# A change to a kernel

A Trainium2 kernel in Tile for eight cores. Each change is traced through the code before it is run; then its result is given, and at the end why.

## The inputs

From the reference program:

~~~python
kernel_name = 'mk_decoder_postln_d1_seqx_r4_3a990d'
~~~

The reference program's inputs, by name, type and shape, before any split over the cores:

~~~text
x: bfloat16 [4, 512, 512]
fside_BxS2xS2_0: bfloat16 [4, 512, 512]
ctx_1024: bfloat16 [4, 512, 256]
L0_attn_Wq: bfloat16 [2048, 512]
L0_attn_Wk: bfloat16 [512, 512]
L0_attn_Wv: bfloat16 [512, 512]
L0_attn_Wo: bfloat16 [512, 2048]
L0_ffn_up_weight: bfloat16 [2048, 512]
L0_ffn_down_weight: bfloat16 [512, 2048]
L0_ffn_up_scale: bfloat16 [2048]
L0_ffn_down_scale: bfloat16 [512]
L0_ffn_output_scale: bfloat16 [1]
~~~

## The kernel

This version passes the check below.

~~~python
import numpy as np
import ml_dtypes
from concourse import bass, mybir
from concourse.kernels.custom_comms.operand import DstId, remote_transfer
from concourse.libnrt import PhysicalAddress, get_dma_mask_from_physical, logical_to_physical_core_id
F32 = mybir.dt.float32
BF = mybir.dt.bfloat16
U16 = mybir.dt.uint16
I32 = mybir.dt.int32
ACT = mybir.ActivationFunctionType
ALU = mybir.AluOpType
X = mybir.AxisListType.X
ET = mybir.EngineType
B, L, D = 4, 512, 512
HD = 64
NKV = 4
NC = 8
ALPHA = 0.015
CSHIFT = 12.0
COUNT = 128 * 64
LN_EPS = 1e-5
EPS = 1e-6
MAGIC = 12582912.0
QUART = [slice(32 * k, 32 * k + 32) for k in range(4)]
GROUPS = [list(range(8))]
EARLY = {"xT", "wkT", "wvT", "wqT0", "wqT1", "tab", "mask", "wt", "kT", "kD", "qT", "fT",
         "osb", "vaug", "neg1", "madd", "oT", "woT"}
LATE = {"sS", "wsa", "xsa", "gmsg", "cmsg", "ab", "hT", "gq", "gqT", "x2", "x2b", "x2T", "fin", "cq", "cqT", "cbc", "gbc", "a_", "aq", "aqT", "xq", "xqT2"}
def input_shard_spec():
    return {
        "x": (("core_a", "core_b"), None, None),
        "fside_BxS2xS2_0": (("core_a", "core_b"), None, None),
        "ctx_1024": (("core_a", "core_b"), None, None),
        "L0_attn_Wq": ("hbm", None),
        "L0_attn_Wk": ("hbm", None),
        "L0_attn_Wv": ("hbm", None),
        "L0_attn_Wo": (None, "hbm"),
    }
def _tables():
    inv = 1.0 / 10000.0 ** (np.arange(0, HD, 2, dtype=np.float64) / HD)
    pos = np.arange(L, dtype=np.float64)
    ang = pos[None, :] * np.repeat(inv, 2)[:, None]
    cos, sin = np.cos(ang), np.sin(ang)
    cos = np.concatenate([cos, cos], 0)
    sin = np.concatenate([sin, sin], 0)
    wt = 8.0 * ALPHA * np.sqrt(np.log(pos + 1.0) / np.log(float(L)))
    wt = np.broadcast_to(wt[None, :], (128, L))
    tab = np.stack([cos, sin, wt], 1).reshape(128, 3 * L)
    k = np.arange(128)
    mask = np.where(k[:, None] <= k[None, :], 0xFFFF, 0).astype(np.uint16)
    qpos = 128 * np.arange(4)[None, :, None] + k[:, None, None]
    madd = np.where(np.arange(L)[None, None, :] <= qpos, 0.0, -3.0e38)
    rot = np.zeros((128, 128), np.float32)
    for e in range(0, 128, 2):
        rot[e + 1, e] = -1.0
        rot[e, e + 1] = 1.0
    bf = ml_dtypes.bfloat16
    one = np.concatenate([tab[:, 0:2 * L], rot], 1).astype(bf)
    return one, tab[:, 2 * L:].astype(bf), mask, madd.astype(bf)
def kernel(tc, ins, outs):
    nc = tc.nc
    x_d = ins["x"]
    out_d = outs[0]
    tab_np, wt_np, mask_np, madd_np = _tables()
    tab_d = nc.inline_tensor(tab_np, name="c_tab")
    mask_d = nc.inline_tensor(mask_np, name="c_mask")
    madd_d = nc.inline_tensor(madd_np, name="c_madd")
    wt_d = nc.inline_tensor(wt_np, name="c_wt")
    idb_d = nc.inline_tensor(np.eye(128).astype(ml_dtypes.bfloat16), name="c_idb")
    idf_d = nc.inline_tensor(np.eye(128).astype(np.float32), name="c_idf")
    pid = nc.partition_id()
    par = pid % 2
    opp = (pid + 1) % 2
    from contextlib import ExitStack
    with ExitStack() as es:
        sb = es.enter_context(tc.tile_pool(name="sb", bufs=1))
        wk = es.enter_context(tc.tile_pool(name="wk", bufs=2))
        early = ExitStack()
        ps = early.enter_context(tc.psum_pool(name="ps", bufs=1))
        at = early.enter_context(tc.tile_pool(name="at", bufs=1))
        late = {}
        def T(shape, dt, name):
            if name in EARLY or name.startswith("pt"):
                return at.tile(shape, dt, name=name)
            if name in LATE:
                return late["pool"].tile(shape, dt, name=name)
            return sb.tile(shape, dt, name=name)
        xT = T([128, 4, L], BF, "xT")
        wkT = T([128, 4, 256], BF, "wkT")
        wvT = T([128, 4, 256], BF, "wvT")
        wqT = [T([128, 4, 512], BF, f"wqT{p}") for p in range(2)]
        woT = T([128, 8, 512], BF, "woT")
        upT = T([128, 4, 2048], BF, "upT")
        dnT = T([128, 16, 512], BF, "dnT")
        tabs = T([128, 2 * L + 128], BF, "tab")
        tab = tabs[:, 0:2 * L].rearrange("p (a q) -> p a q", a=2)
        rot = tabs[:, 2 * L:2 * L + 128]
        wt = T([128, L], BF, "wt")
        mask = T([128, 128], U16, "mask")
        idb = T([128, 128], BF, "idb")
        idf = T([128, 128], F32, "idf")
        xn = T([128, 2, D], BF, "xn")
        gn = T([128, 4, D], BF, "gn")
        cn = T([128, 4, 256], BF, "cn")
        ups = T([16, 128], BF, "ups")
        dns = T([1, 513], BF, "dns")
        with tc.manual_schedule(engines={ET.SP}):
            nc.sync.dma_start_transpose(out=xT[:], in_=x_d[0])
            nc.sync.dma_start_transpose(out=wkT[:], in_=ins["L0_attn_Wk"][:, :])
            nc.sync.dma_start_transpose(out=wqT[0][:, :, 0:128], in_=ins["L0_attn_Wq"][0:128, :])
            nc.sync.dma_start(out=tabs[:], in_=tab_d[:, :])
            nc.sync.dma_start(out=wt[:], in_=wt_d[:, :])
            nc.sync.dma_start_transpose(out=wqT[0][:, :, 128:512], in_=ins["L0_attn_Wq"][128:512, :])
            nc.sync.dma_start_transpose(out=wvT[:], in_=ins["L0_attn_Wv"][:, :])
            nc.sync.dma_start(out=mask[:], in_=mask_d[:, :])
            nc.sync.dma_start_transpose(out=wqT[1][:], in_=ins["L0_attn_Wq"][512:1024, :])
            nc.sync.dma_start(out=idb[:], in_=idb_d[:, :])
            for a in range(2):
                nc.sync.dma_start_transpose(out=woT[:, 4 * a:4 * a + 4, :], in_=ins["L0_attn_Wo"][:, a * 512:(a + 1) * 512])
            g_v = ins["fside_BxS2xS2_0"][0].rearrange("(u a p) d -> a p u d", u=2, a=2)
            c_v = ins["ctx_1024"][0].rearrange("(z a p) (h f) -> z h p a f", z=2, a=2, h=2)
            for i, w in enumerate((par, opp)):
                nc.sync.dma_start(out=gn[:, 2 * i:2 * i + 2, :], in_=g_v[bass.ds(w, 1)].rearrange("o p u d -> (o p) u d"))
            for i, w in enumerate((par, opp)):
                for k, v in enumerate((par, opp)):
                    nc.sync.dma_start(out=cn[:, 2 * i:2 * i + 2, 128 * k:128 * k + 128],
                                      in_=c_v[bass.ds(w, 1), bass.ds(v, 1)].rearrange("o q p a f -> (o q p) a f"))
            nc.sync.dma_start(out=ups[:], in_=ins["L0_ffn_up_scale"].rearrange("(a p) -> a p", p=128))
            nc.sync.dma_start(out=dns[:, 0:512], in_=ins["L0_ffn_down_scale"].rearrange("(o d) -> o d", o=1))
            nc.sync.dma_start(out=dns[:, 512:513], in_=ins["L0_ffn_output_scale"].rearrange("(o d) -> o d", o=1))
            for a in range(4):
                nc.sync.dma_start_transpose(out=upT[:, :, a * 512:(a + 1) * 512], in_=ins["L0_ffn_up_weight"][a * 512:(a + 1) * 512, :])
            for a in range(4):
                nc.sync.dma_start_transpose(out=dnT[:, 4 * a:4 * a + 4, :], in_=ins["L0_ffn_down_weight"][:, a * 512:(a + 1) * 512])
            nc.sync.dma_start(
                out=xn[:], in_=x_d[0].rearrange("(c t p) d -> c p t d", c=2, t=2)[bass.ds(par, 1)].rearrange("o p t d -> (o p) t d"))
            nc.sync.dma_start(out=idf[:], in_=idf_d[:, :])
        neg1 = T([128, 128], BF, "neg1")
        wrm = T([128, 512], BF, "wrm")
        ones1 = T([1, 128], BF, "ones1")
        cbias = T([128, 1], F32, "cbias")
        mhalf = T([128, 1], F32, "mhalf")
        half = T([128, 1], F32, "half")
        vaug = T([128, 4, NKV, 65], BF, "vaug")
        NPT = 3
        pts = [T([128, 4, 2, 512], BF, f"pt{i}") for i in range(NPT)]
        kD = T([128, NKV, L], BF, "kD")
        qT = T([128, NC, L], BF, "qT")
        fT = T([128, NC, L], BF, "fT")
        osb = T([128, 4, 1024], BF, "osb")
        oT = T([128, NC, 512], BF, "oT")
        rec = T([128, NC, 4, 2], F32, "rec")
        x1 = T([128, 2, D], F32, "x1")
        x1b = T([128, 2, D], BF, "x1b")
        upf = T([128, 16], F32, "upf")
        obs = T([128, 1], F32, "obs")
        dbc = T([128, 512], F32, "dbc")
        rgc = T([128, 4], F32, "rgc")
        rcc = T([128, 2], F32, "rcc")
        good = T([128, 64], F32, "good")
        cnt = T([128, 1], F32, "cnt")
        onesf = T([128, 1], F32, "onesf")
        flag = T([1, 1], I32, "flag")
        magp = T([128, 1], F32, "magp")
        magn = T([128, 1], F32, "magn")
        psnd = T([128, 2, D], F32, "psnd")
        prcv = [T([128, D], F32, f"prcv{t}") for t in range(2)]
        recv1 = T([128, 4], F32, "recv1")
        recv2 = T([128, 2], F32, "recv2")
        grcv = T([128, 1028], U16, "grcv")
        crcv = T([128, 516], U16, "crcv")
        every = [T([128, 7, D], BF, f"every{t}") for t in range(2)]
        st = {}
        def warm(n, wm):
            for _ in range(n):
                nc.tensor.matmul(wm, lhsT=wrm[:, 0:128], rhs=wrm[:], start=True, stop=True)
        def k_mm(p):
            acc = ps.tile([128, 512], F32, name="acc", tag="acc", bufs=2)
            for b in range(4):
                nc.tensor.matmul(acc[:], lhsT=wkT[:, b, p * 128:(p + 1) * 128], rhs=xT[:, b, :], start=b == 0, stop=b == 3)
            raw = wk.tile([128, 512], BF, name="raw", tag="kraw", bufs=2)
            nc.scalar.copy(raw[:], acc[:])
            t1 = wk.tile([128, 512], BF, name="t1", tag="kt1", bufs=2)
            nc.gpsimd.tensor_tensor(out=t1[:], in0=raw[:], in1=tab[:, 0, :], op=ALU.mult)
            st["k", p] = raw, t1
        def k_rot(p):
            raw, t1 = st["k", p]
            rps = ps.tile([128, 512], F32, name="rps", tag="acc", bufs=2)
            nc.tensor.matmul(rps[:], lhsT=rot, rhs=raw[:], start=True, stop=True)
            t2 = wk.tile([128, 512], BF, name="t2", tag="t2", bufs=2)
            nc.vector.tensor_tensor(out=t2[:], in0=rps[:], in1=tab[:, 1, :], op=ALU.mult)
            st["kt2", p] = t2
        def k_add(p, i):
            t1, t2 = st["k", p][1], st["kt2", p]
            r, o_ = slice(64 * i, 64 * i + 64), slice(64 * (1 - i), 64 * (1 - i) + 64)
            nc.vector.tensor_tensor(out=kD[r, 2 * p + i, :], in0=t1[r, :], in1=t2[r, :], op=ALU.add)
            (nc.vector if p == 0 and i == 0 else nc.gpsimd).tensor_copy(kD[o_, 2 * p + i, :], kD[r, 2 * p + i, :])
        def v_mm(t):
            acc = ps.tile([128, 256], F32, name="acc", tag="acc", bufs=2)
            for b in range(4):
                nc.tensor.matmul(acc[:], lhsT=xT[:, b, t * 128:(t + 1) * 128], rhs=wvT[:, b, :], start=b == 0, stop=b == 3)
            (nc.scalar.copy if t < 1 else nc.vector.tensor_copy)(vaug[:, t, :, 0:64], acc[:].rearrange("p (h e) -> p h e", h=NKV))
        def q_mm(c):
            acc = ps.tile([128, 512], F32, name="acc", tag="acc", bufs=2)
            m0 = (c % 4) * 128
            for b in range(4):
                nc.tensor.matmul(acc[:], lhsT=wqT[c // 4][:, b, m0:m0 + 128], rhs=xT[:, b, :], start=b == 0, stop=b == 3)
            st["qacc", c] = acc
        def q_raw(c):
            raw = wk.tile([128, 512], BF, name="raw", tag="raw", bufs=3)
            nc.scalar.copy(raw[:], st["qacc", c][:])
            st["raw", c] = raw
        def q_sq(c):
            sq = wk.tile([128, 512], BF, name="sq", tag="sq", bufs=2)
            nc.scalar.activation(sq[:], st["raw", c][:], ACT.Square)
            st["sq", c] = sq
        def q_t1(c, eng):
            t1 = wk.tile([128, 512], BF, name="t1", tag="t1", bufs=2)
            eng.tensor_tensor(out=t1[:], in0=st["raw", c][:], in1=tab[:, 0, :], op=ALU.mult)
            st["t1", c] = t1
        def q_sqr(c, eng):
            sq = wk.tile([128, 512], BF, name="sq", tag="sq", bufs=2)
            eng.tensor_tensor(out=sq[:], in0=st["raw", c][:], in1=st["raw", c][:], op=ALU.mult)
            st["sq", c] = sq
        def q_rot(c):
            rps = ps.tile([128, 512], F32, name="rps", tag="acc", bufs=2)
            nc.tensor.matmul(rps[:], lhsT=rot, rhs=st["raw", c][:], start=True, stop=True)
            st["rps", c] = rps
        def q_t2(c):
            t2 = wk.tile([128, 512], BF, name="t2", tag="t2", bufs=2)
            nc.vector.tensor_tensor(out=t2[:], in0=st["rps", c][:], in1=tab[:, 1, :], op=ALU.mult)
            st["t2", c] = t2
        def q_add(c):
            nc.vector.tensor_tensor(out=qT[:, c, :], in0=st["t1", c][:], in1=st["t2", c][:], op=ALU.add)
        def q_f(c, eng):
            eng.tensor_tensor(out=fT[:, c, :], in0=st["sq", c][:], in1=wt[:], op=ALU.mult)
        def scores(c, jks):
            sc = ps.tile([128, 2, 512], F32, name="sc", tag="sc", bufs=2)
            off = 0
            for jk in jks:
                q0 = 128 * jk
                n = L - q0
                o_ = [sc[:, h, off:off + n] for h in range(2)]
                for h in range(2):
                    r = slice(64 * h, 64 * h + 64)
                    nc.tensor.matmul(o_[h], lhsT=neg1[r, :], rhs=fT[r, c, q0:], start=True, stop=False)
                for h in range(2):
                    r = slice(64 * h, 64 * h + 64)
                    nc.tensor.matmul(o_[h], lhsT=kD[r, c // 2, jk * 128:(jk + 1) * 128], rhs=qT[r, c, q0:], start=False, stop=True)
                st["sc", c, jk] = sc[:, :, off:off + n]
                off += n
        def exps(c, jk):
            nc.scalar.activation(pts[c % NPT][:, jk, :, 128 * jk:], st["sc", c, jk], ACT.Exp, bias=cbias[:], scale=0.125)
        def masks(c, jk):
            dv = pts[c % NPT][:, jk, :, 128 * jk:128 * jk + 128].bitcast(U16)
            (nc.vector if jk < 2 or c == NC - 1 else nc.gpsimd).tensor_tensor(out=dv, in0=dv, in1=mask[:].unsqueeze(1).to_broadcast([128, 2, 128]), op=ALU.bitwise_and)
        def pv(c, i):
            pt = pts[c % NPT]
            o = ps.tile([128, 2, 2, 65], F32, name="o", tag="o", bufs=2)
            for tt in range(2):
                t = 2 * i + tt
                for h in range(2):
                    for jk in range(t + 1):
                        nc.tensor.matmul(o[:, tt, h, :], lhsT=pt[:, jk, h, t * 128:(t + 1) * 128], rhs=vaug[:, jk, c // 2, :],
                                         start=jk == 0, stop=jk == t)
            st["o", c, i] = o
        def norm(c, i):
            o = st["o", c, i]
            rc = rec[:, c, 2 * i:2 * i + 2, :]
            nc.vector.reciprocal(rc, o[:, :, :, 64])
            nc.vector.tensor_tensor(out=osb[:, 2 * i:2 * i + 2, c * 128:(c + 1) * 128].rearrange("p t (h e) -> p t h e", h=2),
                                    in0=o[:, :, :, 0:64], in1=rc.unsqueeze(3).to_broadcast([128, 2, 2, 64]), op=ALU.mult)
        def otr(cs, tag="acc"):
            n = len(cs)
            tp = ps.tile([128, n, 512], BF, name="tp", tag=tag, bufs=2)
            for i, c in enumerate(cs):
                for t in range(4):
                    nc.tensor.transpose(tp[:, i, t * 128:(t + 1) * 128], osb[:, t, c * 128:(c + 1) * 128], idb[:])
            st["tp", cs[0]] = tp
        def otc(cs):
            n = len(cs)
            tp = st["tp", cs[0]]
            nc.vector.tensor_copy(oT[:, cs[0]:cs[0] + n, bass.ds(opp * 256, 256)], tp[:, :, 0:256])
            (nc.scalar.copy if cs[0] >= 4 else nc.vector.tensor_copy)(oT[:, cs[0]:cs[0] + n, bass.ds(par * 256, 256)], tp[:, :, 256:512])
        def ln_a(y):
            st_ = wk.tile([128, 6], F32, name="st", tag="st", bufs=2)
            nc.vector.bn_stats(st_[:], y)
            return ln_rs(st_[:])
        def ln_rs(st_):
            mv = wk.tile([128, 2], F32, name="mv", tag="mv", bufs=2)
            nc.vector.bn_aggr(mv[:], st_)
            rs = wk.tile([128, 1], F32, name="rs", tag="rs", bufs=2)
            nc.vector.tensor_scalar(out=rs[:], in0=mv[:, 1:2], scalar1=LN_EPS, scalar2=None, op0=ALU.add)
            nc.gpsimd.tensor_tensor(out=rs[:], in0=rs[:], in1=mhalf[:], op=ALU.pow)
            return mv, rs
        def ln_b(y, mr, d):
            nc.vector.tensor_scalar(out=d, in0=y, scalar1=mr[0][:, 0:1], scalar2=mr[1][:], op0=ALU.subtract, op1=ALU.mult)
        def wo(i, tt, cs, first, last):
            for c in cs:
                t = 2 * i + tt
                nc.tensor.matmul(st["wo", i, tt], lhsT=oT[:, c, t * 128:(t + 1) * 128], rhs=woT[:, c, :],
                                 start=first and c == cs[0], stop=last and c == cs[-1])
        def sign(t_, c):
            v = t_[:].rearrange("p a b -> p (a b)")[:, c * 1024:(c + 1) * 1024]
            nc.scalar.activation(v, v, ACT.Sign)
        def wcol_a(w, n, steps, key):
            if 0 in steps:
                wa = wk.tile([128, 4, n], U16, name="wa", tag=f"wa{n}", bufs=1)
                nc.vector.tensor_scalar(out=wa[:], in0=w[:].bitcast(U16), scalar1=0x7FFF, scalar2=None, op0=ALU.bitwise_and)
                st[key] = wa[:].bitcast(BF)
            wb = st[key]
            if 1 in steps:
                nc.vector.tensor_tensor(out=wb[:, 0:2], in0=wb[:, 0:2], in1=wb[:, 2:4], op=ALU.max)
            if 2 in steps:
                nc.vector.tensor_tensor(out=wb[:, 0], in0=wb[:, 0], in1=wb[:, 1], op=ALU.max)
        def wcol_b(wb, nb):
            tp = ps.tile([128, nb, 128], BF, name="tpw", tag="o", bufs=2)
            for j in range(nb):
                nc.tensor.transpose(tp[:, j, :], wb[:, 0, j * 128:(j + 1) * 128], idb[:])
            st["tpw"] = tp
        def wcol_c(dst):
            nc.vector.tensor_reduce(out=dst[:], in_=st["tpw"][:], axis=X, op=ALU.max)
            nc.vector.tensor_scalar(out=dst[:], in0=dst[:], scalar1=EPS, scalar2=None, op0=ALU.max)
            nc.vector.reciprocal(dst[:], dst[:])
        def amax_col(src, nb, dst):
            tp = ps.tile([128, nb, 128], BF, name="tpc", tag="o", bufs=2)
            for j in range(nb):
                nc.tensor.transpose(tp[:, j, :], src[:, j * 128:(j + 1) * 128], idb[:])
            nc.vector.tensor_reduce(out=dst, in_=tp[:], axis=X, op=ALU.max, apply_absolute_value=True)
        def exact_attention():
            madd = pts[1][:, :, 0, :]
            nc.gpsimd.dma_start(out=madd, in_=madd_d[:, :, :])
            fx = pts[0][:].rearrange("p j h q -> p j (h q)")
            qx = fx[:, 0, 0:128].rearrange("p (c q) -> p c q", c=1)
            kx = fx[:, 1, 0:512].rearrange("p (o k) -> p o k", o=1)
            vx = fx[:, 2, 0:260].rearrange("p (j o e) -> p j o e", j=4, o=1)
            with tc.For_i(0, 4 * NC) as ct:
                c = ct // 4
                t = ct % 4
                nc.vector.tensor_copy(qx, qT[:, bass.ds(c, 1), bass.ds(t * 128, 128)])
                nc.vector.tensor_copy(kx, kD[:, bass.ds(c // 2, 1), :])
                nc.vector.tensor_copy(vx, vaug[:, :, bass.ds(c // 2, 1), :])
                for h in range(2):
                    r = slice(64 * h, 64 * h + 64)
                    sc = ps.tile([128, 512], F32, name="scx", tag="o", bufs=2)
                    nc.tensor.matmul(sc[:], lhsT=qx[r, 0, :], rhs=kx[r, 0, :], start=True, stop=True)
                    sm = wk.tile([128, 512], F32, name="smx", tag="y", bufs=2)
                    nc.vector.tensor_tensor(out=sm[:].unsqueeze(1), in0=sc[:].unsqueeze(1), in1=madd[:, bass.ds(t, 1), :], op=ALU.add)
                    mx = wk.tile([128, 1], F32, name="mxx", tag="mxx", bufs=2)
                    nc.vector.tensor_reduce(out=mx[:], in_=sm[:], axis=X, op=ALU.max)
                    nc.vector.tensor_scalar(out=mx[:], in0=mx[:], scalar1=-0.125, scalar2=None, op0=ALU.mult)
                    pr = wk.tile([128, 512], BF, name="prx", tag="raw", bufs=3)
                    nc.scalar.activation(pr[:], sm[:], ACT.Exp, bias=mx[:], scale=0.125)
                    tp = ps.tile([128, 4, 128], BF, name="tpp", tag="o", bufs=2)
                    for j in range(4):
                        nc.tensor.transpose(tp[:, j, :], pr[:, j * 128:(j + 1) * 128], idb[:])
                    pT = wk.tile([128, 512], BF, name="pTx", tag="t2", bufs=2)
                    nc.vector.tensor_copy(pT[:].rearrange("p (j q) -> p j q", j=4), tp[:])
                    o = ps.tile([128, 65], F32, name="ox", tag="o", bufs=2)
                    for j in range(4):
                        nc.tensor.matmul(o[:], lhsT=pT[:, j * 128:(j + 1) * 128], rhs=vx[:, j, 0, :], start=j == 0, stop=j == 3)
                    rc = wk.tile([128, 1], F32, name="rcx", tag="rcx", bufs=2)
                    nc.vector.reciprocal(rc[:], o[:, 64:65])
                    nc.vector.tensor_scalar(out=osb[:, bass.ds(t, 1), bass.ds(c * 128 + h * 64, 64)], in0=o[:, 0:64].unsqueeze(1),
                                            scalar1=rc[:], scalar2=None, op0=ALU.mult)
            ox = fx[:, 3, 0:512].rearrange("p (t e) -> p t e", t=4)
            with tc.For_i(0, NC) as c:
                nc.vector.tensor_copy(ox, osb[:, :, bass.ds(c * 128, 128)])
                tp = ps.tile([128, 1, 512], BF, name="tpy", tag="o", bufs=2)
                for t in range(4):
                    nc.tensor.transpose(tp[:, 0, t * 128:(t + 1) * 128], ox[:, t, :], idb[:])
                nc.vector.tensor_copy(oT[:, bass.ds(c, 1), bass.ds(opp * 256, 256)], tp[:, :, 0:256])
                nc.vector.tensor_copy(oT[:, bass.ds(c, 1), bass.ds(par * 256, 256)], tp[:, :, 256:512])
            for i in range(2):
                for tt in range(2):
                    t = 2 * i + tt
                    w = ps.tile([128, 512], F32, name="wox", tag="o", bufs=2)
                    for c in range(NC):
                        nc.tensor.matmul(w[:], lhsT=oT[:, c, t * 128:(t + 1) * 128], rhs=woT[:, c, :], start=c == 0, stop=c == NC - 1)
                    if i == 0:
                        nc.scalar.copy(st["wo", 0, tt], w[:])
                    else:
                        nc.vector.tensor_copy(st["wo", 1, tt], w[:])
        def exchange(cc, parts):
            for arm in tc.SwitchCoreId([ET.Pool]):
                rank = arm.logical % 8
                peer = logical_to_physical_core_id(arm.logical - rank + (rank ^ 1), arm.node_id_4, trn_type="TRN2")
                pa = PhysicalAddress.from_phys(peer)
                for sem, src, dst in parts:
                    cc.remote_dma_fused([remote_transfer(
                        dst_ids=[DstId(rid=pa.rid, pnc=pa.pnc)], dma_engine_mask=get_dma_mask_from_physical(arm.pa.phys, peer),
                        remote_sem=sem.sem, src=src, dst=dst)])
                for sem, src, dst in parts:
                    cc.wait_inc(sem, bin(get_dma_mask_from_physical(peer, arm.pa.phys)).count("1"), acquire=[dst])
        ALLE = {ET.PE, ET.Activation, ET.DVE, ET.Pool}
        man = ExitStack()
        man.enter_context(tc.manual_schedule(engines=ALLE))
        nc.vector.memset(neg1[:], -1.0)
        nc.vector.memset(ones1[:], 1.0)
        nc.vector.memset(cbias[:], -CSHIFT)
        nc.vector.memset(mhalf[:], -0.5)
        nc.vector.memset(half[:], 0.5)
        nc.vector.memset(onesf[:], 1.0)
        nc.vector.memset(magp[:], MAGIC)
        nc.vector.memset(magn[:], -MAGIC)
        nc.gpsimd.memset(wrm[:], 0.0)
        nc.gpsimd.memset(vaug[:, :, :, 64:65], 1.0)
        warm(10, ps.tile([128, 2, 512], F32, name="wm", tag="sc", bufs=2)[:, 0, :])
        k_mm(0)
        q_mm(0)
        k_rot(0)
        wm0 = ps.tile([128, 2, 512], F32, name="wm", tag="sc", bufs=2)[:, 0, :]
        warm(2, wm0)
        q_raw(0)
        q_sq(0)
        q_f(0, nc.gpsimd)
        q_t1(0, nc.vector)
        q_rot(0)
        q_t2(0)
        k_add(0, 0)
        q_add(0)
        q_mm(1)
        q_raw(1)
        q_t1(1, nc.gpsimd)
        q_sqr(1, nc.vector)
        PRE, POST = list(range(NC - 2)), [NC - 2, NC - 1]
        def wo0(tt):
            st["wo", 0, tt] = ps.tile([128, 512], F32, name="wo0", tag="acc", bufs=2)[:]
            wo(0, tt, PRE[:4], True, False)
        for s in range(NC + 1):
            n = s + 2
            if s == 0:
                scores(0, [0])
                exps(0, 0)
                q_rot(1)
                q_t2(1)
                v_mm(0)
                scores(0, [1])
                exps(0, 1)
                scores(0, [2, 3])
                exps(0, 2)
                exps(0, 3)
                q_add(1)
                q_f(1, nc.vector)
                v_mm(1)
                scores(1, [0])
                v_mm(2)
                exps(1, 0)
                k_add(0, 1)
            if 2 <= s < NC:
                scores(s, [0])
                exps(s, 0)
                scores(s, [1])
                exps(s, 1)
            if 2 <= s + 1 < NC:
                q_rot(s + 1)
                q_t2(s + 1)
                q_add(s + 1)
                q_f(s + 1, nc.vector)
            if s < NC:
                masks(s, 0)
            if s >= 1:
                pv(s - 1, 0)
                norm(s - 1, 0)
            if s == 6:
                otr([0, 1])
                otc([0, 1])
            if n < NC:
                q_mm(n)
                q_raw(n)
                q_t1(n, nc.gpsimd)
                q_sqr(n, nc.gpsimd)
            if s == 0:
                scores(1, [1])
                exps(1, 1)
                v_mm(3)
            if s < NC:
                masks(s, 1)
            if 1 <= s < NC:
                scores(s, [2, 3])
                exps(s, 2)
                exps(s, 3)
            if s == 7:
                wcol_b(st["wg"], 4)
                wcol_c(rgc)
            if s >= 1:
                pv(s - 1, 1)
                norm(s - 1, 1)
            if s < NC:
                masks(s, 2)
                masks(s, 3)
            if s == 1:
                k_mm(1)
            if s == 2:
                k_rot(1)
                k_add(1, 0)
                k_add(1, 1)
            if 3 <= s <= 5:
                wcol_a(gn, 512, [s - 3], "wg")
            if s == 6:
                otr([2, 3])
                otc([2, 3])
            if s == 7:
                wo0(0)
        otr(PRE[4:], "o")
        otc(PRE[4:])
        wo0(1)
        rv = rec[:].rearrange("p c t h -> p (c t h)")
        nc.vector.tensor_scalar(out=good[:], in0=rv, scalar1=1.0e-33, scalar2=None, op0=ALU.is_ge)
        nc.vector.scalar_tensor_tensor(out=good[:], in0=rv, scalar=1.0e30, in1=good[:], op0=ALU.is_le, op1=ALU.mult, accum_out=cnt[:])
        otr(POST, "o")
        fl = ps.tile([1, 1], F32, name="fl", tag="o", bufs=2)
        nc.tensor.matmul(fl[:], lhsT=cnt[:], rhs=onesf[:], start=True, stop=True)
        nc.vector.tensor_copy(flag[:], fl[:])
        otc(POST)
        for tt in range(2):
            st["wo", 1, tt] = ps.tile([128, 2, 512], F32, name="wo1", tag="sc", bufs=2)[:, 0, :]
        wo(1, 0, PRE[:4], True, False)
        for tt in range(2):
            wo(0, tt, PRE[4:] + POST, False, True)
        wo(1, 0, PRE[4:] + POST, False, True)
        wo(1, 1, list(range(NC)), True, True)
        with tc.collective(replica_groups=GROUPS, shared_outs=[recv1[:], recv2[:], grcv[:], crcv[:], every[0][:], every[1][:], prcv[0][:], prcv[1][:]],
                           sems=11) as cc:
            ngood = nc.values_load(flag[0:1, 0:1], min_val=0, max_val=COUNT)
            with tc.If(ngood < COUNT):
                exact_attention()
            wcol_a(cn, 256, [0, 1, 2], "wc")
            for tt in range(2):
                nc.scalar.copy(psnd[:, tt, :], st["wo", 0, tt])
            exchange(cc, [(cc.sems[4 + tt], psnd[:, tt, :], prcv[tt][:]) for tt in range(2)])
            for c in range(4):
                sign(upT, c)
            am1 = wk.tile([128, 2, 4], F32, name="am1", tag="am1", bufs=1)
            wm = ps.tile([128, 512], F32, name="wm", tag="acc", bufs=2)[:]
            warm(7, wm)
            xr, ys, lns = [], [], []
            for t in range(2):
                xr.append(wk.tile([128, D], F32, name="xr", tag="xr", bufs=2))
                ys.append(wk.tile([128, D], F32, name="y", tag="y", bufs=2))
            nc.vector.tensor_tensor(out=xr[0][:], in0=xn[:, 0, :], in1=prcv[0][:], op=ALU.add)
            nc.gpsimd.tensor_tensor(out=xr[1][:], in0=xn[:, 1, :], in1=prcv[1][:], op=ALU.add)
            nc.vector.tensor_tensor(out=ys[0][:], in0=st["wo", 1, 0], in1=xr[0][:], op=ALU.add)
            lns.append(ln_a(ys[0][:]))
            nc.vector.tensor_tensor(out=ys[1][:], in0=st["wo", 1, 1], in1=xr[1][:], op=ALU.add)
            nb0 = wk.tile([128, 1], F32, name="nb0", tag="nb0", bufs=1)
            nc.vector.tensor_scalar(out=nb0[:], in0=lns[0][0][:, 0:1], scalar1=lns[0][1][:], scalar2=-1.0, op0=ALU.mult, op1=ALU.mult)
            nc.scalar.activation(x1b[:, 0, :], ys[0][:], ACT.Identity, bias=nb0[:], scale=lns[0][1][:])
            for c in range(4, 8):
                sign(upT, c)
            lns.append(ln_a(ys[1][:]))
            ln_b(ys[1][:], lns[1], x1b[:, 1, :])
            amax_col(x1b[:, 0, :], 4, am1[:, 0, :])
            warm(3, wm)
            amax_col(x1b[:, 1, :], 4, am1[:, 1, :])
            early.close()
            ps = es.enter_context(tc.tile_pool(name="ps2", bufs=1, space=bass.MemoryType.PSUM, reuse_waits="tile"))
            wm = ps.tile([128, 512], F32, name="wm2")[:]
            wl = es.enter_context(tc.tile_pool(name="wl", bufs=1, reuse_waits="tile"))
            late["pool"] = es.enter_context(tc.tile_pool(name="late", bufs=1, reuse_waits="tile"))
            def send_scales(am, rw, nb, snd):
                nc.vector.tensor_tensor(out=snd, in0=am[:, 0, :], in1=am[:, 1, :], op=ALU.max)
                nc.vector.scalar_tensor_tensor(out=snd, in0=snd, scalar=EPS, in1=rw[:], op0=ALU.max, op1=ALU.mult)
            def pair_scales(mine, theirs, nb, name, fill):
                m = wl.tile([128, nb], F32, name=name)
                for lo, hi, other in theirs:
                    nc.vector.scalar_tensor_tensor(out=m[:, lo:hi], in0=mine[:, lo:hi], scalar=EPS * EPS, in1=other, op0=ALU.max, op1=ALU.max)
                nc.gpsimd.tensor_tensor(out=m[:], in0=m[:], in1=half[:].to_broadcast([128, nb]), op=ALU.pow)
                fill()
                outp = []
                for i in range(2):
                    if i == 1:
                        inv = wl.tile([128, nb], F32, name=name + "r")
                        nc.vector.reciprocal(inv[:], m[:])
                        m = inv
                    mh = wl.tile([128, nb], BF, name=f"{name}h{i}")
                    ml = wl.tile([128, nb], BF, name=f"{name}l{i}")
                    nc.vector.tensor_copy(mh[:], m[:])
                    nc.vector.tensor_tensor(out=ml[:], in0=m[:], in1=mh[:], op=ALU.subtract)
                    p_ = ps.tile([128, 512], F32, name="sbc", tag="sc", bufs=2)
                    for k in range(nb):
                        for src, first in ((mh, True), (ml, False)):
                            nc.tensor.matmul(p_[:, k * 128:(k + 1) * 128], lhsT=src[:, k:k + 1].to_broadcast([128, 128]), rhs=idb[:],
                                             start=first, stop=not first)
                    outp.append(p_[:, 0:nb * 128])
                return outp
            def q_max(xs, am, xsc, r):
                nc.vector.tensor_reduce(out=am, in_=xs, axis=X, op=ALU.max, apply_absolute_value=True)
                nc.vector.tensor_scalar(out=xsc, in0=am, scalar1=EPS, scalar2=1.0 / 127.0, op0=ALU.max, op1=ALU.mult)
                nc.vector.reciprocal(r, xsc)
            def q_round(xs, r):
                nc.scalar.activation(xs, xs, ACT.Identity, bias=magp[:], scale=r)
            def q_roundv(xs, r):
                nc.vector.tensor_scalar(out=xs, in0=xs, scalar1=r, scalar2=MAGIC, op0=ALU.mult, op1=ALU.add)
            def q_out(dst, xs, eng="s"):
                if eng == "s":
                    nc.scalar.activation(dst, xs, ACT.Identity, bias=magn[:])
                else:
                    nc.vector.tensor_scalar(out=dst, in0=xs, scalar1=MAGIC, scalar2=None, op0=ALU.subtract)
            def tr_to(dst, src, nb, eng):
                tp = ps.tile([128, nb, 128], BF, name="tpx", tag="o", bufs=2)
                for j in range(nb):
                    nc.tensor.transpose(tp[:, j, :], src[:, j * 128:(j + 1) * 128], idb[:])
                if eng == "v":
                    nc.vector.tensor_scalar(out=dst, in0=tp[:], scalar1=-127.0, scalar2=127.0, op0=ALU.max, op1=ALU.min)
                else:
                    nc.vector.tensor_copy(dst, tp[:])
            def tr2(dst, srcs):
                tp = ps.tile([128, 2, 256], BF, name="tpx", tag="o", bufs=2)
                for i, src in enumerate(srcs):
                    for j in range(2):
                        nc.tensor.transpose(tp[:, j, i * 128:(i + 1) * 128], src[:, j * 128:(j + 1) * 128], idb[:])
                nc.vector.tensor_scalar(out=dst, in0=tp[:], scalar1=-127.0, scalar2=127.0, op0=ALU.max, op1=ALU.min)
            def row_bcast(cols, dst):
                nb = len(cols)
                p_ = ps.tile([128, 512], F32, name="rbp", tag="sc", bufs=2)
                for j, col in enumerate(cols):
                    nc.tensor.transpose(p_[:, j * 128:(j + 1) * 128], col.to_broadcast([128, 128]), idf[:])
                nc.scalar.copy(dst, p_[:, 0:nb * 128])
            def send_rank0(cc, t, parts):
                for arm in tc.SwitchCoreId([ET.Pool]):
                    rank = arm.logical % 8
                    root = logical_to_physical_core_id(arm.logical - rank, arm.node_id_4, trn_type="TRN2")
                    pa = PhysicalAddress.from_phys(root)
                    mask_ = get_dma_mask_from_physical(arm.pa.phys, root)
                    for sem, r in parts if rank else ():
                        cc.remote_dma_fused([remote_transfer(
                            dst_ids=[DstId(rid=pa.rid, pnc=pa.pnc)], dma_engine_mask=mask_, remote_sem=sem.sem,
                            src=fin[r, t, :], dst=every[t][r, rank - 1, :])])
                    if rank == 0:
                        total = 0
                        for r_ in range(1, 8):
                            other = logical_to_physical_core_id(arm.logical + r_, arm.node_id_4, trn_type="TRN2")
                            total += bin(get_dma_mask_from_physical(other, root)).count("1")
                        for sem, r in parts:
                            cc.wait_inc(sem, total, acquire=[every[t][r]])
            xsc = T([128, 2], F32, "xsc")
            asc = T([128, 2], F32, "asc")
            xq = T([128, 2, D], BF, "xq")
            gq = T([128, 2, D], BF, "gq")
            xqT2 = T([128, 4, 256], BF, "xqT2")
            gmsg = T([128, 1028], U16, "gmsg")
            cmsg = T([128, 516], U16, "cmsg")
            gT, gscs = [], []
            cT, cscs = [], []
            for m_ in (gmsg, grcv):
                gT.append(m_[:, 0:1024].bitcast(BF).rearrange("p (b r) -> p b r", b=4))
                gscs.append(m_[:, 1024:1028].bitcast(F32))
            for m_ in (cmsg, crcv):
                cT.append(m_[:, 0:512].bitcast(BF).rearrange("p (b r) -> p b r", b=2))
                cscs.append(m_[:, 512:516].bitcast(F32))
            gbc = T([128, 512], F32, "gbc")
            sS = T([128, 512], F32, "sS")
            a_ = T([128, 2, 256], F32, "a_")
            ab = T([128, 2, 256], BF, "ab")
            cq = T([128, 2, 256], BF, "cq")
            aq = T([128, 2, 256], BF, "aq")
            aqT = T([128, 2, 256], BF, "aqT")
            cbc = T([128, 512], F32, "cbc")
            x2 = T([128, 2, D], F32, "x2")
            x2b = T([128, 2, D], BF, "x2b")
            x2T = T([128, 4, 256], BF, "x2T")
            hT = T([128, 16, 256], BF, "hT")
            qm = T([128, 8], F32, "qm")
            qr = T([128, 8], F32, "qr")
            wsa = T([128, 2, 512], F32, "wsa")
            xsa = T([128, 2, 512], F32, "xsa")
            snd1 = T([128, 4], F32, "snd1")
            snd2 = T([128, 2], F32, "snd2")
            fin = T([128, 2, D], BF, "fin")
            wcol_b(st["wc"], 2)
            warm(12, wm)
            send_scales(am1, rgc, 4, snd1[:])
            exchange(cc, [(cc.sems[0], snd1[:], recv1[:])])
            wcol_c(rcc)
            sign(dnT, 0)
            sign(dnT, 1)
            sbc, rsbc = pair_scales(snd1, [(0, 4, recv1[:])], 4, "m1",
                                    lambda: [ln_b(ys[t][:], lns[t], x1[:, t, :]) for t in range(2)])
            warm(18, wm)
            nc.scalar.copy(sS[:], rsbc)
            for j in range(2):
                nc.vector.tensor_tensor(out=wsa[:, j, :], in0=gn[:, j, :], in1=sbc, op=ALU.mult)
            for t in range(2):
                nc.gpsimd.tensor_tensor(out=xsa[:, t, :], in0=x1[:, t, :], in1=sS[:], op=ALU.mult)
            q_max(wsa[:], qm[:, 2:4], gscs[0], qr[:, 2:4])
            q_round(wsa[:, 0, :], qr[:, 2:3])
            q_max(xsa[:, 0, :], qm[:, 0:1], xsc[:, 0:1], qr[:, 0:1])
            q_round(xsa[:, 0, :], qr[:, 0:1])
            q_roundv(wsa[:, 1, :], qr[:, 3:4])
            for t in range(2):
                q_out(gq[:, t, :], wsa[:, t, :], "v")
            q_max(xsa[:, 1, :], qm[:, 1:2], xsc[:, 1:2], qr[:, 1:2])
            q_out(xq[:, 0, :], xsa[:, 0, :], "s")
            q_round(xsa[:, 1, :], qr[:, 1:2])
            for t in range(2):
                tr_to(gT[0][:, :, t * 128:(t + 1) * 128], gq[:, t, :], 4, "v")
            warm(2, wm)
            q_out(xq[:, 1, :], xsa[:, 1, :], "s")
            exchange(cc, [(cc.sems[6], gmsg[:], grcv[:])])
            accs = [ps.tile([128, 512], F32, name="acc", tag="acc", bufs=2) for t in range(2)]
            def up_mm(t, i):
                for b in range(4):
                    nc.tensor.matmul(accs[t][:, 256 * i:256 * i + 256], lhsT=xqT2[:, b, t * 128:(t + 1) * 128], rhs=gT[i][:, b, :], start=b == 0, stop=b == 3)
            tr_to(xqT2[:, :, 0:128], xq[:, 0, :], 4, "v")
            row_bcast([gscs[0][:, 0:1], gscs[0][:, 1:2]], gbc[:, 0:256])
            warm(1, wm)
            up_mm(0, 0)
            tr_to(xqT2[:, :, 128:256], xq[:, 1, :], 4, "v")
            row_bcast([gscs[1][:, 0:1], gscs[1][:, 1:2]], gbc[:, 256:512])
            up_mm(0, 1)
            up_mm(1, 0)
            up_mm(1, 1)
            warm(6, wm)
            gb4 = gbc[:].rearrange("p (a u f) -> p a u f", a=2, u=2)
            hg, th, hu, g1 = [], [], [], []
            for nm, l_ in (("hg", hg), ("th", th), ("hu", hu), ("g1", g1)):
                for t in range(2):
                    l_.append(wl.tile([128, 2, 128], F32, name=f"{nm}{t}"))
            am2 = wl.tile([128, 2, 2], F32, name="am2")
            def h_part(t, u, dst):
                a4 = accs[t][:].rearrange("p (a u f) -> p a u f", a=2, u=2)
                nc.vector.scalar_tensor_tensor(out=dst[t][:], in0=a4[:, :, u, :], scalar=xsc[:, t:t + 1], in1=gb4[:, :, u, :], op0=ALU.mult, op1=ALU.mult)
            def g1_part(t):
                nc.vector.scalar_tensor_tensor(out=g1[t][:], in0=th[t][:], scalar=1.0, in1=hg[t][:], op0=ALU.add, op1=ALU.mult)
            def a_part(t):
                nc.vector.scalar_tensor_tensor(out=a_[:, t, :].rearrange("p (a f) -> p a f", a=2), in0=g1[t][:], scalar=0.5, in1=hu[t][:], op0=ALU.mult, op1=ALU.mult)
                nc.scalar.copy(ab[:, t, :], a_[:, t, :])
            h_part(0, 0, hg)
            nc.scalar.activation(th[0][:], hg[0][:], ACT.Tanh, scale=0.5)
            h_part(0, 1, hu)
            h_part(1, 0, hg)
            nc.scalar.activation(th[1][:], hg[1][:], ACT.Tanh, scale=0.5)
            g1_part(0)
            h_part(1, 1, hu)
            a_part(0)
            g1_part(1)
            a_part(1)
            for t in range(2):
                amax_col(ab[:, t, :], 2, am2[:, t, :])
            send_scales(am2, rcc, 2, snd2[:])
            exchange(cc, [(cc.sems[1], snd2[:], recv2[:])])
            obp = ps.tile([128, 1], F32, name="obp", tag="o", bufs=2)
            nc.tensor.matmul(obp[:], lhsT=ones1[:], rhs=dns[:, 512:513], start=True, stop=True)
            upp = ps.tile([128, 16], BF, name="upp", tag="acc", bufs=2)
            nc.tensor.transpose(upp[:], ups[:], idb[0:16, 0:16])
            dbp = ps.tile([128, 512], F32, name="dbp", tag="o", bufs=2)
            nc.tensor.matmul(dbp[:], lhsT=ones1[:], rhs=dns[:, 0:512], start=True, stop=True)
            warm(6, wm)
            for c in range(2, 5):
                sign(dnT, c)
            sbc2, rsbc2 = pair_scales(snd2, [(0, 1, recv2[:, 1:2]), (1, 2, recv2[:, 0:1])], 2, "m2",
                                      lambda: [nc.vector.tensor_copy(upf[:], upp[:]), nc.vector.tensor_copy(obs[:], obp[:]), nc.scalar.activation(dbc[:], dbp[:], ACT.Identity, scale=obs[:])])
            warm(8, wm)
            nc.scalar.copy(sS[:, 0:256], rsbc2)
            w2 = wsa[:, 0, :].rearrange("p (a f) -> p a f", a=2)
            xa = xsa[:, 0, :].rearrange("p (a f) -> p a f", a=2)
            nc.vector.tensor_tensor(out=w2, in0=cn[:, 0:2, :], in1=sbc2.unsqueeze(1).to_broadcast([128, 2, 256]), op=ALU.mult)
            nc.gpsimd.tensor_tensor(out=xa, in0=a_[:], in1=sS[:, 0:256].unsqueeze(1).to_broadcast([128, 2, 256]), op=ALU.mult)
            q_max(w2, qm[:, 2:4], cscs[0], qr[:, 2:4])
            for j in range(2):
                q_roundv(w2[:, j, :], qr[:, 2 + j:3 + j])
            q_out(cq[:].rearrange("p a f -> p (a f)"), wsa[:, 0, :], "v")
            q_max(xa, qm[:, 0:2], asc[:], qr[:, 0:2])
            tr2(cT[0], [cq[:, 0, :], cq[:, 1, :]])
            warm(2, wm)
            exchange(cc, [(cc.sems[7], cmsg[:], crcv[:])])
            for t in range(2):
                q_roundv(xa[:, t, :], qr[:, t:t + 1])
            q_out(aq[:].rearrange("p a f -> p (a f)"), xsa[:, 0, :], "v")
            tr2(aqT[:], [aq[:, 0, :], aq[:, 1, :]])
            row_bcast([cscs[0][:, 0:1], cscs[0][:, 1:2]], cbc[:, 0:256])
            accs, oth, ys, lns = [], [], [], []
            for t in range(2):
                accs.append(ps.tile([128, 512], F32, name="acc", tag="acc", bufs=2))
                oth.append(ps.tile([128, 512], F32, name="oth", tag="o", bufs=2))
                ys.append(wk.tile([128, D], F32, name="y", tag="y", bufs=2))
                for b in range(2):
                    nc.tensor.matmul(accs[t][:, 0:256], lhsT=aqT[:, b, t * 128:(t + 1) * 128], rhs=cT[0][:, b, :], start=b == 0, stop=b == 1)
                if t == 0:
                    row_bcast([cscs[1][:, 0:1], cscs[1][:, 1:2]], cbc[:, 256:512])
                for b in range(2):
                    nc.tensor.matmul(oth[t][:, 0:256], lhsT=aqT[:, b, t * 128:(t + 1) * 128], rhs=cT[1][:, 1 - b, :], start=b == 0, stop=b == 1)
            for c in range(5, 8):
                sign(dnT, c)
            def y_part(t, i):
                w = (par, opp)[i]
                nc.vector.scalar_tensor_tensor(out=ys[t][:, bass.ds(w * 256, 256)], in0=(accs, oth)[i][t][:, 0:256], scalar=asc[:, t:t + 1],
                                               in1=cbc[:, 256 * i:256 * i + 256], op0=ALU.mult, op1=ALU.mult)
            def y_stats(t):
                nc.vector.tensor_tensor(out=ys[t][:], in0=ys[t][:], in1=x1[:, t, :], op=ALU.add)
                lns.append(ln_a(ys[t][:]))
            def x2_out(t):
                tp = ps.tile([128, 4, 128], BF, name="tpx", tag="o", bufs=2)
                for j in range(4):
                    nc.tensor.transpose(tp[:, j, :], x2b[:, t, j * 128:(j + 1) * 128], idb[:])
                if t == 0:
                    nc.vector.tensor_copy(x2T[:, :, 0:128], tp[:])
                else:
                    nc.scalar.copy(x2T[:, :, 128:256], tp[:])
            y_part(0, 0)
            y_part(0, 1)
            y_stats(0)
            warm(12, wm)
            y_part(1, 0)
            ln_b(ys[0][:], lns[0], x2b[:, 0, :])
            y_part(1, 1)
            x2_out(0)
            y_stats(1)
            ln_b(ys[1][:], lns[1], x2b[:, 1, :])
            for t in range(2):
                ts_ = slice(t * 128, (t + 1) * 128)
                for h in range(0, 16, 2):
                    acc = ps.tile([128, 2, 128], F32, name="acch", tag="o" if h % 4 else "acc", bufs=2)
                    for i in range(2):
                        for b in range(4):
                            nc.tensor.matmul(acc[:, i, :], lhsT=upT[:, b, (h + i) * 128:(h + i + 1) * 128], rhs=x2T[:, b, ts_], start=b == 0, stop=b == 3)
                    if h < 8:
                        nc.scalar.activation(hT[:, h, ts_], acc[:, 0, :], ACT.Relu, scale=upf[:, h:h + 1])
                    else:
                        nc.vector.tensor_scalar(out=hT[:, h, ts_], in0=acc[:, 0, :], scalar1=upf[:, h:h + 1], scalar2=0.0, op0=ALU.mult, op1=ALU.max)
                    nc.scalar.activation(hT[:, h + 1, ts_], acc[:, 1, :], ACT.Relu, scale=upf[:, h + 1:h + 2])
                if t == 0:
                    x2_out(1)
                    for k in range(2):
                        ln_b(ys[k][:], lns[k], x2[:, k, :])
                y = wk.tile([128, D], F32, name="y", tag="y", bufs=2)
                npc = 2 if t == 0 else 4
                w_ = 512 // npc
                st_ = wk.tile([128, npc, 6], F32, name="st2", tag=f"st2{t}", bufs=1)
                for c in range(npc):
                    acc = ps.tile([128, 512], F32, name="accd", tag="sc", bufs=2)
                    cs = slice(w_ * c, w_ * c + w_)
                    for h in range(16):
                        nc.tensor.matmul(acc[:, 0:w_], lhsT=hT[:, h, ts_], rhs=dnT[:, h, cs], start=h == 0, stop=h == 15)
                    nc.vector.tensor_tensor(out=y[:, cs], in0=acc[:, 0:w_], in1=dbc[:, cs], op=ALU.mult)
                    nc.vector.tensor_tensor(out=y[:, cs], in0=y[:, cs], in1=x2[:, t, cs], op=ALU.add)
                    nc.vector.bn_stats(st_[:, c, :], y[:, cs])
                mr = ln_rs(st_[:].rearrange("p c s -> p (c s)"))
                ln_b(y[:], mr, fin[:, t, :])
                if t == 0:
                    send_rank0(cc, 0, [(cc.sems[2], slice(0, 128))])
                else:
                    send_rank0(cc, 1, [(cc.sems[k], p) for k, p in zip((3, 8, 9, 10), QUART)])
        man.close()
        for t in range(2):
            o_v = out_d.rearrange("b (c t p) d -> t p (b c) d", c=2, t=2)[t]
            with tc.If(pid == 0):
                nc.sync.dma_start(out=o_v[:, 0, :], in_=fin[:, t, :])
                for p in ((slice(0, 128),) if t == 0 else QUART):
                    nc.sync.dma_start(out=o_v[p, 1:8, :], in_=every[t][p, :, :])
~~~

## The check

Each version is built for the chip and then run in the instruction-level simulator with its race detector on. The run must end, and the outputs must be finite and agree with the reference within bounds. A version can fail by a data race, a semaphore race, a deadlock, NaN or inf, wrong values, a read of memory that it has not written, or a refusal by the build. The simulator fills memory that was never written with NaN and refuses most reads of bytes that still belong to an earlier tile. Tile gives a tile its slot at its first write; tiles of one tag take their slots in the order in which the code first writes them, while other ready work may be reordered; a deadlock over slots is found when the kernel is built. The race detector takes semaphore waits and drains, with what follows from them, as order. Queue order serves between TensorE's matmuls and transposes, except in the row-tile case below; on another engine it does not order a compute instruction's write after an earlier compute instruction's read, whatever the distance. It also counts as data races, when nothing orders them, two engines on one PSUM bank and 32-partition quadrant, reads included; two matmuls from different row tiles of one tiling mode into one bank and quadrant; and two Pool instructions in which different Q7 cores both read or both write the same 16 partitions, the cores being counted from each operand's start partition. A wait on an engine's compute instruction covers its earlier compute instructions. Most reads of SBUF or PSUM bytes last written under another tensor's name are refused, padding included.

## Change 1, to the kernel above

~~~diff
--- before.py
+++ after.py
@@ -290,8 +290,7 @@
             mv = wk.tile([128, 2], F32, name="mv", tag="mv", bufs=2)
             nc.vector.bn_aggr(mv[:], st_)
             rs = wk.tile([128, 1], F32, name="rs", tag="rs", bufs=2)
-            nc.vector.tensor_scalar(out=rs[:], in0=mv[:, 1:2], scalar1=LN_EPS, scalar2=None, op0=ALU.add)
-            nc.gpsimd.tensor_tensor(out=rs[:], in0=rs[:], in1=mhalf[:], op=ALU.pow)
+            nc.gpsimd.tensor_scalar(out=rs[:], in0=mv[:, 1:2], scalar1=LN_EPS, scalar2=-0.5, op0=ALU.add, op1=ALU.pow)
             return mv, rs
         def ln_b(y, mr, d):
             nc.vector.tensor_scalar(out=d, in0=y, scalar1=mr[0][:, 0:1], scalar2=mr[1][:], op0=ALU.subtract, op1=ALU.mult)
@@ -685,11 +684,11 @@
                 nc.gpsimd.tensor_tensor(out=xsa[:, t, :], in0=x1[:, t, :], in1=sS[:], op=ALU.mult)
             q_max(wsa[:], qm[:, 2:4], gscs[0], qr[:, 2:4])
             q_round(wsa[:, 0, :], qr[:, 2:3])
+            q_out(gq[:, 0, :], wsa[:, 0, :], "s")
             q_max(xsa[:, 0, :], qm[:, 0:1], xsc[:, 0:1], qr[:, 0:1])
             q_round(xsa[:, 0, :], qr[:, 0:1])
             q_roundv(wsa[:, 1, :], qr[:, 3:4])
-            for t in range(2):
-                q_out(gq[:, t, :], wsa[:, t, :], "v")
+            q_out(gq[:, 1, :], wsa[:, 1, :], "v")
             q_max(xsa[:, 1, :], qm[:, 1:2], xsc[:, 1:2], qr[:, 1:2])
             q_out(xq[:, 0, :], xsa[:, 0, :], "s")
             q_round(xsa[:, 1, :], qr[:, 1:2])
@@ -763,13 +762,14 @@
             q_out(cq[:].rearrange("p a f -> p (a f)"), wsa[:, 0, :], "v")
             q_max(xa, qm[:, 0:2], asc[:], qr[:, 0:2])
             tr2(cT[0], [cq[:, 0, :], cq[:, 1, :]])
-            warm(2, wm)
+            warm(5, wm)
             exchange(cc, [(cc.sems[7], cmsg[:], crcv[:])])
-            for t in range(2):
-                q_roundv(xa[:, t, :], qr[:, t:t + 1])
+            q_round(xa[:, 0, :], qr[:, 0:1])
+            q_roundv(xa[:, 1, :], qr[:, 1:2])
             q_out(aq[:].rearrange("p a f -> p (a f)"), xsa[:, 0, :], "v")
             tr2(aqT[:], [aq[:, 0, :], aq[:, 1, :]])
             row_bcast([cscs[0][:, 0:1], cscs[0][:, 1:2]], cbc[:, 0:256])
+            warm(1, wm)
             accs, oth, ys, lns = [], [], [], []
             for t in range(2):
                 accs.append(ps.tile([128, 512], F32, name="acc", tag="acc", bufs=2))
@@ -801,7 +801,7 @@
             y_part(0, 0)
             y_part(0, 1)
             y_stats(0)
-            warm(12, wm)
+            warm(9, wm)
             y_part(1, 0)
             ln_b(ys[0][:], lns[0], x2b[:, 0, :])
             y_part(1, 1)
~~~

### Trace

1. The diff, hunk by hunk.
 - `ln_rs`: a DVE add and a Pool `tensor_tensor` power become one Pool `tensor_scalar`. It touches `mv` and `rs` (tags "mv" and "rs", two slots each), and `mhalf` loses its reader.
 - Gate quantisation: `q_out(gq[:, 0, :], ...)` goes from DVE to ACT and earlier in the text, while `gq[:, 1, :]` stays on DVE. It touches `gq`, `wsa`, `magn`.
 - Context quantisation: `warm(2, wm)` becomes 5, `xa[:, 0, :]` is rounded by ACT instead of DVE, and a `warm(1, wm)` follows `row_bcast`. It touches `xsa`, `qr`, `magp` and the `wm2` bank.
 - `warm(12, wm)` becomes 9 after `y_stats(0)`.

2. Is the new Pool operand set legal? `in0=mv[:, 1:2]` is [128,1] F32 in SBUF, since `mv` comes from `wk`, an SBUF pool. The output `rs` is F32 [128,1] in SBUF. No PSUM operand appears, so the rule that GpSimd cannot touch PSUM is kept. Both scalars are immediates, LN_EPS and -0.5, so no pointer dtype enters. The start partition is 0 and the element offset 1 is 4 bytes, aligned for F32.

3. Is the power legal in that form? The passing lines run `op=ALU.pow` on Pool as `tensor_tensor`, so Pool has the operation there. Whether the `tensor_scalar` form takes it as its second operation the Trainium skill does not say, and the printed lines contain no other Pool `tensor_scalar`. Both operations are arithmetic, with no bitwise mix. This stays a residual doubt about the build, with no printed line against it.

4. Does the value stay the same? Before: rs = var + 1e-5, then rs to the power of -0.5 from `mhalf`, which holds -0.5. Now: (var + 1e-5) to the power of -0.5, with op0 first and op1 second. The variance is not negative, so the base is at least about 1e-5 and no NaN arises. Column 1 of `bn_aggr` is the column the removed line read.

5. Who orders the Pool read of `mv`? The writer is `nc.vector.bn_aggr(mv[:], st_)` on DVE, and the reader is now on Pool. Both are traced tile accesses, so Tile emits a DVE-to-Pool semaphore. The later consumers `ln_b` (DVE, `mr[1][:]`), the `nb0` line (DVE) and `scale=lns[0][1][:]` (ACT) get waits on the Pool write. The removed DVE add carried no wait that another line needs: its job was to order `mv` before the power, and the direct edge does that.

6. Slots of "mv" and "rs", two each, over the six calls.
 - Calls 1 and 2 are the two attention rows. Their last readers are the `ln_b(ys[t][:], lns[t], x1[:, t, :])` pair inside the `fill` of the first `pair_scales`.
 - Calls 3 and 4 are `y_stats(0)` and `y_stats(1)`, later in the text on DVE. Pool's first write of `rs` in call 3 waits for a DVE `ln_b` already passed, with no dependence forward.
 - Their last readers are `ln_b(ys[k][:], lns[k], x2[:, k, :])`, placed after `x2_out(1)` and before call 5's `ln_rs` for t = 0. Call 6 follows in the t = 1 trip and reuses call 4's slot, also released there.
 So no wait points at a later instruction of its own queue. The first writer of `rs` changed engine, but the tag order did not.

7. Could Pool order against the exchanges make a cycle? Pool in text order: `exchange` of `psnd`, then `xr[1]`, rs 1, rs 2, later `exchange` on `sems[0]`. rs 1 needs `bn_aggr` of `ys[0]`, which needs `xr[0]` (DVE) and received data, both before it. rs 2 needs `ys[1]`, which needs `xr[1]`, a Pool instruction earlier in the queue. Calls 3 and 4 come after `exchange` on `sems[7]`, as did the power before. No edge leads back, and semaphores and transfer masks are untouched.

8. Pool neighbours and Q7 cores: `rs` and `mv` both start at partition 0, so core k handles 16k to 16k+15 in each instruction, and neighbouring `xr[1]` and `xsa` operands start at 0 as well. No differing cores meet on a partition group.

9. Second hunk, ACT queue: round `wsa[:, 0]`, out `gq[:, 0]`, round `xsa[:, 0]`, out `xq[:, 0]`, round `xsa[:, 1]`, out `xq[:, 1]`. DVE queue: q_max of `wsa`, q_max of `xsa[:, 0]`, round `wsa[:, 1]`, out `gq[:, 1]`, q_max of `xsa[:, 1]`, `tr_to`. Is `wsa[:, 0]` finished when ACT reads it again? The read after write lies on one engine; the Trainium skill's VectorE page warns that such reads need a semaphore, and Tile tracks that dependence by tile access. `xq` already follows the same round-then-out pair on ACT.

10. `gq` lies in the late pool, opened with `reuse_waits="tile"`, over memory of the closed `at` pool. Its first writer is now ACT. Are the old accessors of those bytes covered? Waits come with the taking tile's first write, whatever engine makes it, and the text order of first writes (`wsa`, `xsa`, `gq`, then `xq`) is kept. The DVE half `gq[:, 1]` writes other bytes; its order behind old accessors is tied to the slot grant. The readers, PE transposes in `tr_to`, come after both halves in text and wait for ACT and DVE.

11. Values of the ACT out: Identity of x with bias `magn` = -12582912 gives x minus MAGIC, the amount the DVE form subtracts, exact for integers this small. The output is BF in SBUF, so the PSUM dtype rule does not enter.

12. Third hunk. `xa` is `xsa[:, 0, :]` split as 2 x 256, so `xa[:, 0, :]` covers columns 0 to 255 and `xa[:, 1, :]` 256 to 511. ACT writes the first and DVE the second, disjoint. `qr[:, 0:1]` comes from the DVE reciprocal in `q_max(xa, qm[:, 0:2], asc[:], qr[:, 0:2])`, earlier. Does the DVE reader of both halves, `q_out(aq[:]..., xsa[:, 0, :], "v")`, get a wait on ACT? It reads the whole range, so Tile adds one. ACT's next work, the `cbc` copy and `sign(dnT, 5..7)`, stands behind the round; the round needs only Pool's `xa` product and DVE's reciprocal, so it cannot wait on those. `MAGIC` from `magp` equals the DVE immediate; the fused ACT rounding can differ on a near tie only, and other rows are already rounded in that form.

13. Warm matmuls: the target is `wm2`, [128,512] F32, exactly one 2 KiB bank. Tags sc, o and acc take two banks each, so 6 + 1 = 7 of 8. Each warm has `start=True` and reads only `wrm`, written by the Pool memset and held in `sb`. The single `warm(1, wm)` sits between `row_bcast` and the "acc" matmuls, in another bank, so no open group is cleared.

14. Weighing: no race, cycle or unwritten read was found. The riskiest new access is Pool's read of `mv[:, 1:2]`, closed by `nc.vector.bn_aggr(mv[:], st_)` as a tracked writer. The only remaining doubt is a build refusal of the Pool `tensor_scalar` power. The forecast is that the version will pass.

Verdict before the run: it passes the check (chance of passing: 85 in 100).

### Result

The version was refused by the build.

~~~text
AssertionError: tensor_scalar on nc.gpsimd: op0=add and op1=pow must each be one of bypass, add, subtract, mult, max, min, is_equal, is_gt, is_ge, is_le, is_lt, the Pool engine's TENSOR_SCALAR op set (neuron-cc: NCC_IXCG966 "Instruction engine check failed (Pool)"; a bit-vector op pair is a Vector-engine-only form there, NCC_IBIR766). not_equal and the bit-vector ops run on nc.vector.tensor_scalar; divide, pow, mod and abs_max on neither engine's tensor_scalar
~~~

## Trying a fix

The message refuses `tensor_scalar` on `nc.gpsimd` because op1=pow is outside the Pool set that it lists; op0=add is inside. The line is the new one in `ln_rs`, which joins `op0=ALU.add` and `op1=ALU.pow`. Step 3 left this form as a doubt and did not settle it. `nc.vector.tensor_scalar` is no way out, since the message allows pow on neither engine's form. The repair has to take the power from the form that passed, Pool's `tensor_tensor` with `mhalf`, and may keep the listed add on Pool, so that the DVE add stays removed. All six calls share `ln_rs`, and no other printed line puts a `tensor_scalar` on Pool.

~~~diff
--- before.py
+++ after.py
@@ -291,5 +291,6 @@
             nc.vector.bn_aggr(mv[:], st_)
             rs = wk.tile([128, 1], F32, name="rs", tag="rs", bufs=2)
-            nc.gpsimd.tensor_scalar(out=rs[:], in0=mv[:, 1:2], scalar1=LN_EPS, scalar2=-0.5, op0=ALU.add, op1=ALU.pow)
+            nc.gpsimd.tensor_scalar(out=rs[:], in0=mv[:, 1:2], scalar1=LN_EPS, scalar2=None, op0=ALU.add)
+            nc.gpsimd.tensor_tensor(out=rs[:], in0=rs[:], in1=mhalf[:], op=ALU.pow)
             return mv, rs
         def ln_b(y, mr, d):
~~~

The add is in the listed set and the power is the line that passed, so the refusal should go. New is a Pool write of `rs` read by the next Pool instruction: Tile tracks it, and both start at partition 0, so each core meets its own partitions. No tile or byte is added. The later hunks were not reached by the first run; their ACT roundings and seven-bank PSUM layout look sound, so a hidden fault weighs little. Chance of passing: 90 in 100.

The patched version was refused by the build.

~~~text
(TensorTensor: I-352)Source Kernel "test_kernel:timed_kernel"File "kernel.py",line 256 [ERROR] [NCC_EBIR039] Integer operation bitwise_and with dtype uint16 not supported on Pool engine - This operation/dtype combination is not supported on Pool engine. Bitwise ops (and, or, xor, not) are only supported on DVE for 32-bit integers. abs_value_int is a unary op and not valid for TensorTensor.
~~~

### A second try, on top of the first

The run shows that the refusal of `op1=pow` is gone; another build refusal now shows. It names line 256, the `masks` line, and `bitwise_and` with uint16 on Pool, which that line issues for jk 2 and 3 when c is below 7. The change did not touch this line, and the starting kernel passed with it, so what exposed it is not printed. The one new instruction form of the first patch is a Pool `tensor_scalar` add; likely it plays a part. The repair has to remove both: every mask runs on `nc.vector`, as jk 0, jk 1 and c = 7 already do, and the epsilon is added on Pool by `tensor_tensor` from a filled column. No other printed bitwise operation is on Pool; `wcol_a` uses DVE.

~~~diff
--- before.py
+++ after.py
@@ -141,4 +141,5 @@
         cbias = T([128, 1], F32, "cbias")
         mhalf = T([128, 1], F32, "mhalf")
+        leps = T([128, 1], F32, "leps")
         half = T([128, 1], F32, "half")
         vaug = T([128, 4, NKV, 65], BF, "vaug")
@@ -254,5 +255,5 @@
         def masks(c, jk):
             dv = pts[c % NPT][:, jk, :, 128 * jk:128 * jk + 128].bitcast(U16)
-            (nc.vector if jk < 2 or c == NC - 1 else nc.gpsimd).tensor_tensor(out=dv, in0=dv, in1=mask[:].unsqueeze(1).to_broadcast([128, 2, 128]), op=ALU.bitwise_and)
+            nc.vector.tensor_tensor(out=dv, in0=dv, in1=mask[:].unsqueeze(1).to_broadcast([128, 2, 128]), op=ALU.bitwise_and)
         def pv(c, i):
             pt = pts[c % NPT]
@@ -291,5 +292,5 @@
             nc.vector.bn_aggr(mv[:], st_)
             rs = wk.tile([128, 1], F32, name="rs", tag="rs", bufs=2)
-            nc.gpsimd.tensor_scalar(out=rs[:], in0=mv[:, 1:2], scalar1=LN_EPS, scalar2=None, op0=ALU.add)
+            nc.gpsimd.tensor_tensor(out=rs[:], in0=mv[:, 1:2], in1=leps[:], op=ALU.add)
             nc.gpsimd.tensor_tensor(out=rs[:], in0=rs[:], in1=mhalf[:], op=ALU.pow)
             return mv, rs
@@ -400,4 +401,5 @@
         nc.vector.memset(cbias[:], -CSHIFT)
         nc.vector.memset(mhalf[:], -0.5)
+        nc.vector.memset(leps[:], LN_EPS)
         nc.vector.memset(half[:], 0.5)
         nc.vector.memset(onesf[:], 1.0)
~~~

No bitwise operation and no `tensor_scalar` is left on Pool. The moved masks wait only for exponentials and PE reads earlier in the text, so no cycle arises. `leps` adds one small padded column; about 195 of 208 KiB per partition are in use by a rough count. What remains open is why the unchanged mask line was accepted before, and whether uint16 masks on DVE meet a further refusal. Chance of passing: 77 in 100.

The patched version passed the check.

The pass confirms that this version builds and keeps the hunks outside `ln_rs`, none tested alone; it was not run on a chip. It cures the refusals but gives up Pool's masks for jk 2 and 3. The last try changed two things, so neither is proven necessary, and its "likely it plays a part" stays a guess. "wait only for exponentials and PE reads" is false: masks also read `mask`, loaded by DMA.

## Why change 1 failed

Each operation of a `tensor_scalar` has to be in the set of the engine that runs it; the first message gives Pool's set and leaves `pow` out. Before the change, the power was a Pool `tensor_tensor` with its exponent in `mhalf`, and the add a DVE `tensor_scalar` with `add` alone. Those two forms kept `ln_rs` within what the build takes.

The second message states a further rule: a bitwise operation with a 16-bit integer dtype is not supported on Pool. The `masks` line broke that rule before the change too, and the starting kernel passed with it, so the rule alone does not account for the second refusal. What that refused version had and the starting kernel had not, within `ln_rs`, was the epsilon add as a Pool `tensor_scalar`. The pass came with that form replaced and the masks moved together, so the runs do not separate the two. The masks also pass on DVE as uint16, although the message speaks of 32-bit integers there.

The trace in hindsight. Step 3 went wrong. It asked the right question about `op0=ALU.add, op1=ALU.pow`, then leaned on `tensor_tensor` having `pow` on Pool and left the rest as a residual doubt. Step 14 named a build refusal of this very form, still called Pool's read of `mv[:, 1:2]` the riskiest new access, and forecast a pass.

The printed code held a hint, not proof: the kernel spends a [128,1] constant `mhalf`, a [128,1] `half` broadcast in `pair_scales`, and a separate DVE add, and every `ALU.pow` in it is a Pool `tensor_tensor`. Step 3 also noted that no other Pool `tensor_scalar` is printed. That observation called for caution about the add as well, and the first try kept the add in that form, which the first message lists as allowed; no run shows that the add itself is at fault.

Step 1's "`mhalf` loses its reader" is right for the change; the patched version gives it its reader back. Step 10 says DVE's order is "tied to the slot grant" without quoting a line. The patched version keeps the hunks of steps 9 to 13, and it passed the check, which bears out their conclusion that those hunks do no harm there. It also still reads `mv[:, 1:2]` on Pool, so the access of step 5 passed the race detector.

To carry over. When a change fuses two instructions into one `tensor_scalar`, or moves one to another engine, check each operation against that instruction's own set on that engine: `pow` passing in a Pool `tensor_tensor` says nothing for `tensor_scalar`, which by the message refuses it on both Pool and Vector.
